# A change to a kernel

A Trainium2 kernel in raw Bass. Each change is traced through the code before it is run; then its result is given, and at the end why.

## The inputs

From the reference program:

~~~python
kernel_name = 'mk_gps_d1_gnn_r8_7035f7'
~~~

The reference program's inputs, by name, type and shape:

~~~text
x: float32 [6250, 256]
src: int32 [100000]
dst: int32 [100000]
edge_type_8: int32 [100000]
L0_gnn_bases: float32 [2, 30, 256, 256]
L0_gnn_coeffs: float32 [2, 8, 30]
L0_gnn_self_loops: float32 [2, 256, 256]
L0_mix_wq: float32 [256, 256]
L0_mix_bq: float32 [256]
L0_mix_wk: float32 [256, 256]
L0_mix_bk: float32 [256]
L0_mix_wv: float32 [256, 256]
L0_mix_bv: float32 [256]
L0_mix_wo: float32 [256, 256]
L0_mix_bo: float32 [256]
L0_ffn_router_w: float32 [32, 256]
L0_ffn_router_b: float32 [32]
L0_ffn_W1: float32 [32, 256, 64]
L0_ffn_b1: float32 [32, 64]
L0_ffn_W2: float32 [32, 64, 256]
L0_ffn_b2: float32 [32, 256]
~~~

## The kernel

This version passes the check below. Parts that the changes do not touch are left out, as marked.

~~~python
from contextlib import ExitStack
import numpy as np
import concourse.bass as bass
from concourse import mybir
F32 = mybir.dt.float32
F32R = mybir.dt.float32r
BF16 = mybir.dt.bfloat16
I32 = mybir.dt.int32
ALU = mybir.AluOpType
ACT = mybir.ActivationFunctionType
AX = mybir.AxisListType
ds = bass.ds
P = 128
N, D = 6250, 256
NB = -(-N // P)
NP = NB * P
LAST = N - (NB - 1) * P
H2 = D // P
NE = 100000
NT = -(-NE // P)
R = 8
NBASE = 30
RW = R + 1
TPG = 4
# ... lines 25 to 28 left out
HALF = 2
ROW = D + 4
SKIP = 1 << 20
XS, XG = 16, 4
WARM = 116
HD = 32
E, HID = 32, 64
MAXT = (NP + E * (P - 1)) // P
EPS = 1e-5
PAD_DST = 8 * N
assert MAXT % XS == 0
def take(eng, sem, n=1):
    eng.wait_ge(sem, n)
    eng.sem_inc(sem, -n)
class Scope:
    def __init__(self, nc, ctx, tag):
        self.nc, self.ctx, self.tag = nc, ctx, tag
    def sb(self, name, shape, dt=F32):
        return self.ctx.enter_context(self.nc.sbuf_tensor(f"{self.tag}_{name}", shape, dt))
    def ps(self, name, shape, dt=F32):
        return self.ctx.enter_context(self.nc.psum_tensor(f"{self.tag}_{name}", shape, dt))
    def sem(self, name):
        return self.nc.alloc_semaphore(f"{self.tag}_{name}")
def blocks_in_twos(eng, step):
    step(0, 0, False)
    with eng.Fori(0, NB // 2) as i:
        step(i * 2 + 1, 1, True)
        step(i * 2 + 2, 0, True)
class Shared:
    def __init__(self, nc, ctx):
        s = Scope(nc, ctx, "g")
        self.xT = s.sb("xT", [P, H2, NP])
        self.dst = s.sb("dst", [P, NTP])
        self.idx = s.sb("idx", [P, NTP], I32)
        self.bound = s.sb("bound", [1, P], I32)
        self.reuse = s.sb("reuse", [1, NG - RG], I32)
        self.iota = s.sb("iota", [P, P])
        self.ident = s.sb("ident", [P, P])
# ... lines 67 to 74 stand in the diff
        dram = lambda name, shape, dt: nc.dram_tensor(name, shape, dt).ap()
        self.table = [dram(f"table{l}", (NP * RW, D), F32) for l in range(2)]
        self.wrel = dram("wrel", (2 * 4 * R, D * D // 4), F32)
        self.bounds = dram("bounds", (P,), I32)
        self.bucket = dram("bucket", (MAXT * P, ROW), F32)
def by_input(ap):
    return ap.rearrange("r (p o) -> p r o", p=D // 4)
def load_weights(eng, g, a, wr, l, sem):
    for h in range(H2):
        for j in range(2):
            at = (l * 4 + 2 * h + j) * R
            eng.dma_start(wr[j * (P // 2):(j + 1) * (P // 2), h, 0:R * D].rearrange("p (r o) -> p r o", r=R),
                          by_input(g.wrel[at:at + R, :])).then_inc(sem, 16)
    eng.dma_start(wr[:, :, R * D:], a["L0_gnn_self_loops"][l].rearrange("(h p) o -> p h o", p=P)).then_inc(sem, 16)
WEIGHTS_IN = 16 * 5
def table_rows(g, l, b):
    return g.table[l][ds(b * (P * RW), P * RW), :].rearrange("(p r) d -> p (r d)", r=RW)
def startup(nc, g, a):
    G = 7
# ... lines 94 to 99 left out
    CH = [(lo, min(lo + 512, RW * D)) for lo in range(0, RW * D, 512)]
    NC = len(CH)
    NPAIR = (NB + 1) // 2
    with ExitStack() as ctx:
        s = Scope(nc, ctx, "pre")
        xs = s.sb("xs", [P, NB, D])
        st = s.sb("st", [P, G, 6])
        mv = s.sb("mv", [P, 2, G, 2])
        sd = s.sb("sd", [P, 2, 2, G])
        eps = s.sb("eps", [P, 1])
# ... lines 110 to 113 left out
        before = s.sb("before", [P, NG - 1])
# ... lines 115 to 126 left out
        rows = xs[:, :, :].rearrange("p b d -> p (b d)")[:, 0:2 * RW * D].rearrange("p (k n) -> p k n", k=2)
# ... lines 128 to 132 left out
        pT = psum[:, 4:6, :].rearrange("p k (j n) -> p (k j) n", j=2)
        x_in = [s.sem(f"x_in{c}") for c in range(NCH)]
        x_pad, io, const_ok, e_in = (s.sem(n) for n in ("x_pad", "io", "const_ok", "e_in"))
        var_ok, std_ok, xn_ok, xT_ps, xT_ok = (s.sem(n) for n in ("var_ok", "std_ok", "xn_ok", "xT_ps", "xT_ok"))
        bi_ok, bi_out, bound_in = (s.sem(n) for n in ("bi_ok", "bi_out", "bound_in"))
# ... lines 138 to 145 left out
        block = ctx.enter_context(nc.Block())
# ... lines 147 to 149 left out
        def _(eng):
# ... lines 151 to 162 left out
            def load(n):
# ... lines 164 to 178 left out
        def _(eng):
            eng.memset(cf[:, :, :], 0.0).then_inc(cf_zero, 1)
            eng.memset(xs[:, NB - 1, :], 0.0).then_inc(x_pad, 1)
            eng.iota(idi[:, :], [[-1, P]], base=0, channel_multiplier=1).then_inc(io, 1)
            eng.iota(iti[:, :], [[1, P]], base=0, channel_multiplier=0).then_inc(io, 1)
            eng.iota(bni[:, :], [[P, NB + 1]], base=0, channel_multiplier=0).then_inc(io, 1)
            eng.iota(b128i[:, :], [[1, 1]], base=0, channel_multiplier=P).then_inc(io, 1)
            eng.iota(uio[:, :], [[1, NG - RG]], base=2, channel_multiplier=0).then_inc(io, 1)
            eng.dma_start(dsti[:, :], a["dst"]).then_inc(e_in, 16)
            eng.dma_start(eti[:, :], a["edge_type_8"]).then_inc(e_in, 16)
            eng.dma_start(srci[:, :], a["src"]).then_inc(e_in, 16)
            eng.dma_start(dl[:, :], a["dst"][P - 1:P, :].to_broadcast([P, NTP])).then_inc(e_in, 16)
            eng.wait_ge(bi_ok, 1)
            eng.dma_start(g.bounds.rearrange("(p c) -> p c", c=1), bi[:, :]).then_inc(bi_out, 16)
            eng.wait_ge(bi_out, 16)
            eng.dma_start(g.bound[:, :], g.bounds.rearrange("(a w) -> a w", a=1)).then_inc(bound_in, 16)
            eng.wait_ge(bound_in, 16)
        @block.vector
        def _(eng):
            V = nc.vector
            def seq(ins):
                ins.then_inc(dve_own, 1)
                take(eng, dve_own)
            def norm(c):
                eng.wait_ge(x_in[c], 16 if c < NCH - 1 else 32)
                for j in range(G):
                    ins = V.bn_stats(st[:, j, :], xs[:, c * G + j, :])
# ... lines 206 to 208 left out
                for j in range(G):
                    ins = V.bn_aggr(mv[:, c % 2, j, :], st[:, j, :])
# ... lines 211 to 213 left out
                for j in range(G):
                    ins = V.tensor_scalar(xs[:, c * G + j, :], xs[:, c * G + j, :], mv[:, c % 2, j, 0:1],
# ... lines 216 to 243 left out
            for h in range(H2):
                eng.wait_ge(split_ok, h + 1)
                ins = V.tensor_tensor(wlow[:, h, :], rows[:, h, :], whigh[:, h, :], ALU.subtract)
# ... lines 247 to 296 left out
            def root(c):
                eng.wait_ge(var_ok, c + 1)
                nc.scalar.activation(sd[:, c % 2, 0, :], mv[:, c % 2, :, 1], ACT.Sqrt, bias=eps[:, :]).then_inc(std_ok, 1)
# ... lines 300 to 347 left out
class Aggregate:
# ... lines 349 to 354 left out
        self.pagg = s.ps("pagg", [P, 2, 512])
# ... lines 356 to 359 left out
        self.agg_ok, self.agg_free = sems["agg_ok"], sems["agg_free"]
# ... lines 361 to 365 left out
    def count(self, eng, between=None):
# ... lines 367 to 371 left out
    def gather(self, eng):
        for q in range(NG):
# ... lines 374 to 377 left out
            for t in range(min(TPG, NT - q * TPG)):
                at = q * TPG + t
# ... lines 380 to 382 left out
    def begin(self, eng):
# ... lines 384 to 386 left out
        if self.l == 0:
            for j in range(RG):
                ins = self.nc.vector.memset(self.ring[:, j, :, D:ROW], 1.0)
            ins.then_inc(self.ring_ok, 1)
    def end(self, eng):
        take(eng, self.agg_free, 2)
        for h in range(HALF):
            take(eng, self.oh_free[h])
    def onehots(self, eng, b, seq):
        n = TPG // HALF
        q0, q1 = self.groups_of(eng, b)
        seq(self.nc.vector.tensor_scalar(self.col[:, :], self.g.iota[:, :], self.g.blockno[:, ds(b, 1)], None, ALU.add))
        with eng.Fori(q0, q1 + 1) as q:
            for h in range(HALF):
                take(eng, self.oh_free[h])
                self.nc.vector.tensor_tensor(self.oh[:, h, :, :], self.col[:, :].unsqueeze(1).to_broadcast([P, n, P]),
                                             self.g.dst[:, ds(q * TPG + h * n, n)].unsqueeze(2).to_broadcast([P, n, P]),
                                             ALU.is_equal).then_inc(self.oh_ok[h], 1)
    def sum(self, eng, b, k):
        nc, g, pagg, n = self.nc, self.g, self.pagg, TPG // HALF
# ... lines 407 to 409 left out
        with eng.Fori(q0, q1 + 1) as q:
            eng.wait_ge(self.groups_in, q + 1)
            for h in range(HALF):
                take(eng, self.oh_ok[h])
                for i in range(n):
                    t = h * n + i
                    mm = nc.tensor.matmul(pagg[:, k, 0:self.width], self.oh[:, h, i, :],
# ... lines 417 to 424 left out
def gnn_first(nc, g, a):
    W = 3
    CW = RW * D // (2 * W)
    with ExitStack() as ctx:
        s = Scope(nc, ctx, "gnn0")
        agg = Aggregate(nc, s, g, 0)
        rows = s.sb("rows", [P, 2, RW * D])
# ... lines 432 to 435 left out
        own = s.sb("own", [P, 2, D])
# ... lines 437 to 440 left out
        cut = s.sb("cut", [P, 2, H2, P])
# ... lines 442 to 446 left out
        mask = s.sb("mask", [P, P])
        ksum = s.sb("ksum", [P, H2])
        zrow = s.sb("zrow", [P, ROW])
        pm = s.ps("pm", [P, W, 512])
        pT = s.ps("pT", [P, 512])
        pk = s.ps("pk", [P, 512])
        pkv = s.ps("pkv", [P, 512])
        wr_in, kv_in, zrow_ok, zeroed = (s.sem(n) for n in ("wr_in", "kv_in", "zrow_ok", "zeroed"))
        xn_ok, xT_ps, high_ok, low_ok, split_ok = (s.sem(n) for n in ("xn_ok", "xT_ps", "high_ok", "low_ok", "split_ok"))
        chunk_ok, chunk_free, rows_ok = (s.sem(n) for n in ("chunk_ok", "chunk_free", "rows_ok"))
        cut_ok, p_ok, p_free, kt_ok, er_ok, kf_ok, kv_done = (s.sem(n) for n in (
            "cut_ok", "p_ok", "p_free", "kt_ok", "er_ok", "kf_ok", "kv_done"))
        own_in = [s.sem(f"own_in{k}") for k in range(2)]
# ... lines 460 to 463 left out
        block = ctx.enter_context(nc.Block())
        @block.sync
        def _(eng):
            ZT = MAXT // XS
            def zeros(q):
                if q % 12 == 6 and q // 12 < XS:
                    c = q // 12
                    eng.dma_start(g.bucket[c * ZT * P:(c + 1) * ZT * P, :].rearrange("(t p) d -> p t d", p=P),
                                  zrow[:, :].unsqueeze(1).to_broadcast([P, ZT, ROW])).then_inc(zeroed, 16)
            load_weights(eng, g, a, rows, 1, wr_in)
            eng.dma_start(wkv[:, :, 0:D], mat("L0_mix_wk")).then_inc(kv_in, 16)
            eng.dma_start(wkv[:, :, D:2 * D], mat("L0_mix_wv")).then_inc(kv_in, 16)
            eng.dma_start(bkv[:, 0:D], row("L0_mix_bk")).then_inc(kv_in, 16)
            eng.dma_start(bkv[:, D:2 * D], row("L0_mix_bv")).then_inc(kv_in, 16)
            eng.wait_ge(zrow_ok, 2)
            agg.count(eng, zeros)
            eng.wait_ge(zeroed, 16 * XS)
            eng.wait_ge(kv_in, 64)
            eng.wait_ge(wr_in, WEIGHTS_IN)
        @block.gpsimd
        def _(eng):
            agg.gather(eng)
        @block.vector
        def _(eng):
            V = nc.vector
            def seq(ins):
                ins.then_inc(dve_own, 1)
                take(eng, dve_own)
            def low_part():
                take(eng, high_ok)
                V.tensor_tensor(low[:, :, :], pT[:, 0:D].rearrange("p (h n) -> p h n", h=H2), high[:, :, :],
                                ALU.subtract).then_inc(low_ok, 1)
            def keys(k):
                take(eng, er_ok)
                V.scalar_tensor_tensor(out=kf[:, k, :], in0=ke[:, k, :], scalar=1.0, in1=kr[:, k, :],
                                       op0=ALU.min, op1=ALU.add).then_inc(kf_ok, 1)
            def finish(b, k):
                take(eng, agg.agg_ok)
                seq(V.tensor_scalar(dm[:, :], agg.pagg[:, k, D:D + 1], 1.0, None, ALU.max))
                seq(V.reciprocal(g.dinv[:, ds(b, 1)], dm[:, :]))
                take(eng, own_in[k], 16)
                seq(V.scalar_tensor_tensor(out=xn[:, :], in0=agg.pagg[:, k, 0:D], scalar=g.dinv[:, ds(b, 1)],
                                           in1=own[:, k, :], op0=ALU.mult, op1=ALU.add))
                eng.sem_inc(agg.agg_free, 1)
                V.tensor_scalar(xn[:, :], xn[:, :], 0.0, None, ALU.max).then_inc(xn_ok, 1)
            def front(k):
                take(eng, p_ok)
                V.tensor_tensor(kt[:, k, :], pk[:, 0:D], bkv[:, 0:D], ALU.add).then_inc(kt_ok, 1)
                V.tensor_tensor(vb[:, k, :, 0:P], pk[:, D:2 * D].rearrange("p (h n) -> p h n", h=H2),
                                bkv[:, D:2 * D].rearrange("p (h n) -> p h n", h=H2), ALU.add).then_inc(p_free, 1)
            def step(b, k, prev):
                agg.onehots(eng, b, seq)
                if prev:
                    low_part()
                    keys(1 - k)
                finish(b, k)
                front(k)
            eng.sem_inc(p_free, 1)
            agg.begin(eng)
# ... lines 523 to 526 left out
            seq(V.memset(mask[:, :], 0.0))
            for h in range(P // HD):
                ins = V.memset(mask[h * HD:(h + 1) * HD, h * HD:(h + 1) * HD], 1.0)
            seq(ins)
            for h in range(H2):
                eng.wait_ge(split_ok, h + 1)
                ins = V.tensor_tensor(wlow[:, h, :], rows[:, h, :], whigh[:, h, :], ALU.subtract)
            ins.then_inc(split_ok, 1)
            eng.wait_ge(kv_in, 64)
            blocks_in_twos(eng, step)
            low_part()
            keys((NB - 1) % 2)
# ... lines 539 to 549 stand in the diff
            def project(k):
                take(eng, cut_ok)
                take(eng, p_free)
                for h in range(H2):
                    mm = nc.tensor.matmul(pk[:, :], cut[:, k, h, :], wkv[:, h, :], start=(h == 0), stop=(h == H2 - 1))
                mm.then_inc(p_ok, 1)
            def outer(k, last=False):
                take(eng, kf_ok)
                n = LAST if last else P
                for h in range(H2):
                    mm = nc.tensor.matmul(pkv[:, h * D:h * D + P + 2], kf[0:n, k, h * P:(h + 1) * P], vb[0:n, k, h, :],
                                          start=False, stop=(last and h == H2 - 1), skip_group_check=True)
                if last:
                    mm.then_inc(kv_done, 1)
            def multiply():
                take(eng, low_ok)
                x, w = (high, low), (whigh, wlow)
                for n in range(2 * W):
                    take(eng, chunk_free)
                    for h in range(H2):
                        for i, j in ((0, 0), (0, 1), (1, 0)):
                            mm = nc.tensor.matmul(pm[:, n % W, 0:CW], x[i][:, h, :], w[j][:, h, n * CW:(n + 1) * CW],
                                                  start=(h == i + j == 0), stop=(h == H2 - 1 and i == 1))
                    mm.then_inc(chunk_ok, 1)
            def step(b, k, prev):
                agg.sum(eng, b, k)
                project(k)
                if prev:
                    outer(1 - k)
                    multiply()
                take(eng, xn_ok)
                for h in range(H2):
                    mm = nc.tensor.transpose(pT[:, h * P:(h + 1) * P], xn[:, h * P:(h + 1) * P], g.ident[:, :])
                mm.then_inc(xT_ps, 1)
# ... lines 584 to 590 left out
            eng.sem_inc(agg.groups_in, -NG)
        @block.scalar
        def _(eng):
            def high_part():
                take(eng, xT_ps)
                nc.scalar.copy(high[:, :, :], pT[:, 0:D].rearrange("p (h n) -> p h n", h=H2)).then_inc(high_ok, 1)
            def store(b, k):
                take(eng, stored[k], 16)
                for n in range(2 * W):
                    take(eng, chunk_ok)
                    ins = nc.scalar.copy(rows[:, k, n * CW:(n + 1) * CW], pm[:, n % W, 0:CW])
                    ins.then_inc(chunk_free if n < 2 * W - 1 else rows_ok, 1)
                take(eng, rows_ok)
                eng.sem_inc(chunk_free, 1)
                eng.dma_start(table_rows(g, 1, b), rows[:, k, :]).then_inc(stored[k], 16)
            def step(b, k, prev):
                if prev:
                    high_part()
                nc.scalar.copy(cut[:, k, :, :], g.xT[:, :, ds(b * P, P)]).then_inc(cut_ok, 1)
                mine = g.table[0][ds(b * (P * RW), P * RW), :].rearrange("(p r) d -> p r d", r=RW)
                eng.dma_start(own[:, k, :], mine[:, R, :]).then_inc(own_in[k], 16)
                if prev:
                    store(b - 1, 1 - k)
                take(eng, kt_ok)
                nc.scalar.activation(ke[:, k, :], kt[:, k, :], ACT.Exp)
                nc.scalar.activation(kr[:, k, :], kt[:, k, :], ACT.Relu).then_inc(er_ok, 1)
            eng.sem_inc(chunk_free, W)
            for k in range(2):
                eng.sem_inc(stored[k], 16)
            eng.wait_ge(wr_in, WEIGHTS_IN)
            for h in range(H2):
                nc.scalar.copy(whigh[:, h, :], rows[:, h, :]).then_inc(split_ok, 1)
            blocks_in_twos(eng, step)
            high_part()
            store(NB - 1, (NB - 1) % 2)
            for k in range(2):
                eng.wait_ge(stored[k], 16)
def gnn_second(nc, g, a, r):
    with ExitStack() as ctx:
        s = Scope(nc, ctx, "gnn1")
        agg = Aggregate(nc, s, g, 1)
        own = s.sb("own", [P, 2, D])
        xb = s.sb("xb", [P, 2, D])
# ... lines 634 to 669 stand in the diff
            eng.dma_start(bq[:, :], a["L0_mix_bq"]).then_inc(q_in, 16)
            eng.dma_start(wo[:, :, :], mat("L0_mix_wo")).then_inc(load, 16)
            eng.dma_start(bo[:, :], a["L0_mix_bo"].rearrange("(o d) -> o d", o=1).to_broadcast([P, D])).then_inc(load, 16)
            eng.dma_start(rw[:, :, :], a["L0_ffn_router_w"].rearrange("(h p) e -> p h e", p=P)).then_inc(load, 16)
            agg.count(eng)
        @block.gpsimd
        def _(eng):
            eng.iota(nodei[:, :], [[P, NB]], base=0, channel_multiplier=1).then_inc(node_ok, 1)
            agg.gather(eng)
        @block.vector
        def _(eng):
            V = nc.vector
# ... lines 682 to 855 stand in the diff
        self.lg = s.sb("lg", [P, NB * E])
def experts(nc, g, a, r, out):
    with ExitStack() as ctx:
        s = Scope(nc, ctx, "exp")
        less = s.sb("less", [P, E, E])
        rank = s.sb("rank", [P, NB * E])
        below = s.sb("below", [P, E])
        rb = s.sb("rb", [P, E])
        mx = s.sb("mx", [P, 2, NB])
        oh = s.sb("oh", [P, NB * E], BF16)
        run = s.sb("run", [P, 2, (NB + 1) * E], BF16)
        tl = s.sb("tl", [1, MAXT, E])
        tri = s.sb("tri", [P, P], BF16)
        one = s.sb("one", [P, P], BF16)
        cnt = s.sb("cnt", [P, 4, E])
        cnti = s.sb("cnti", [P, 2, E], I32)
        pos = s.sb("pos", [P, NB])
# ... lines 873 to 884 stand in the diff
        pT, ph, py = psum[:, 0:2, :], psum[0:HID, 2:4, :], psum[:, 4:6, :]
# ... lines 886 to 892 stand in the diff
        x_in = [s.sem(f"x_in{k}") for k in range(XS // XG)]
        w_in = s.sem("w_in")
        landed = [s.sem(f"landed{k}") for k in range(XS)]
        block = ctx.enter_context(nc.Block())
        cuts = [(lo, min(lo + 512, NB * E)) for lo in range(0, NB * E, 512)]
        def experts_of(eng, t):
            return nc.values_load_multi_w_load_instructions(
                tei[0:1, t:t + XG], engines=[eng.engine], min_val=0, max_val=E - 1,
                skip_runtime_bounds_check_because="a tile's expert is limited to E - 1 when it is made")[1]
        @block.sync
        def _(eng):
            eng.dma_start(rb[:, :], a["L0_ffn_router_b"].rearrange("(o d) -> o d", o=1).to_broadcast([P, E])).then_inc(rb_in, 16)
            eng.dma_start(w1[:, :, :], a["ffn_first"]).then_inc(w_in, 16)
            eng.dma_start(w2[:, :, :], a["ffn_second"]).then_inc(w_in, 16)
            eng.wait_ge(scattered, 16 * NB)
            for c in range(MAXT // XG):
                lo = c * XG % XS
                for u in range(lo, lo + XG):
                    if c * XG >= XS:
                        eng.wait_ge(landed[u], 16 * (c * XG // XS))
                eng.dma_start(xb[:, lo:lo + XG, :], g.bucket[c * XG * P:(c + 1) * XG * P, :].rearrange("(t p) d -> p t d", p=P)
                              ).then_inc(x_in[c % (XS // XG)], 16)
            for k in range(XS):
                eng.wait_ge(landed[k], 16 * (MAXT // XS))
        @block.gpsimd
        def _(eng):
            nc.gpsimd.memset(one[:, :], 1.0).then_inc(one_ok, 1)
            eng.wait_ge(one_ok, 1)
            nc.gpsimd.affine_select(out=tri[:, :], in_=one[:, :], compare_op=ALU.is_gt, fill=0.0, base=0,
                                    pattern=[[1, P]], channel_multiplier=-1).then_inc(one_ok, 1)
            eng.wait_ge(pos_ok, 1)
            for b in range(NB):
                eng.indirect_dma_start(g.bucket[:, :], bass.IndirectOffsetOnAxis(ap=posi[:, b:b + 1], axis=0),
                                       r.x2[:, b, :], None).then_inc(scattered, 16)
                if b == NB - 5:
                    eng.sem_inc(nearly, 1)
            for t in range(MAXT):
                eng.wait_ge(y_ok, t + 1)
                eng.indirect_dma_start(out[:, :], bass.IndirectOffsetOnAxis(ap=xb[:, t % XS, D:D + 1].bitcast(I32), axis=0),
                                       xb[:, t % XS, 0:D], None, bounds_check=N - 1, oob_is_err=False
                                       ).then_inc(landed[t % XS], 16)
        @block.tensor
        def _(eng):
            def turn(t):
                for h in range(H2):
                    mm = nc.tensor.transpose(pT[:, t % 2, h * P:(h + 1) * P], xf[:, t % 8, h * P:(h + 1) * P], g.ident[:, :])
                mm.then_inc(xT_ps, 1)
            def hidden(t):
                for h in range(H2):
                    mm = nc.tensor.matmul(ph[:, t % 2, 0:P], ws[:, t % 4, h * HID:(h + 1) * HID], xT[:, t % 2, h, :],
                                          start=(h == 0), stop=(h == H2 - 1))
                mm.then_inc(h_ps, 1)
# ... lines 945 to 951 left out
            for n, (lo, hi) in enumerate(cuts):
                nc.tensor.matmul(pr[:, n, 0:hi - lo], tri[:, :], oh[:, lo:hi], start=True, stop=False)
                mm = nc.tensor.matmul(pr[:, n, 0:hi - lo], one[:, :], acc[:, lo:hi], start=False, stop=True)
            mm.then_inc(rank_ps, 1)
# ... lines 956 to 959 left out
            eng.wait_ge(nearly, 1)
            for n in range(WARM):
                nc.tensor.matmul(psum[:, 6 + n % 2, :], tri[:, :], run[:, 0, 0:512], start=True, stop=True)
            for t in range(MAXT + 4):
# ... lines 964 to 971 left out
                if t < MAXT:
                    eng.wait_ge(xf_ok, t + 1)
# ... lines 974 to 978 left out
        @block.vector
        def _(eng):
            V = nc.vector
            def seq(ins):
                ins.then_inc(dve_own, 1)
                take(eng, dve_own)
            def norm(t):
                if t % XG == 0:
                    eng.wait_ge(x_in[t % XS // XG], 16 * (t // XS + 1))
                if t >= 8:
                    eng.wait_ge(xT_ps, t - 7)
                x = xb[:, t % XS, :]
                V.tensor_scalar(xf[:, t % 8, :], x[:, 0:D], x[:, D + 1:D + 2], x[:, D + 2:D + 3],
                                ALU.subtract, ALU.mult).then_inc(xf_ok, 1)
            def result(t):
# ... lines 994 to 999 stand in the diff
                                row.unsqueeze(2).to_broadcast([P, E, E]), ALU.is_lt))
            lg, oh_ = (t.rearrange("p (b e) -> p b e", e=E) for t in (r.lg[:, :], oh[:, :]))
# ... lines 1002 to 1007 stand in the diff
            seq(V.tensor_tensor(lg, lg, most(0), ALU.is_equal))
            seq(V.tensor_tensor(lg, lg, every(below[:, :]), ALU.mult))
            seq(V.tensor_reduce(mx[:, 1, :], lg, AX.X, ALU.min))
            seq(V.tensor_tensor(oh_, every(below[:, :]), most(1), ALU.is_equal))
            V.memset(run[:, :, 0:E], 0.0)
            seq(V.tensor_copy(run[:, 0, E:], oh[:, :]))
            for n in range(6):
                old, new, by = run[:, n % 2, :], run[:, 1 - n % 2, :], E << n
                V.tensor_copy(new[:, E:E + by], old[:, E:E + by])
                seq(V.tensor_tensor(new[:, E + by:], old[:, E + by:], old[:, E:-by], ALU.add))
            eng.sem_inc(oh_ok, 1)
            eng.wait_ge(cnt_ps, 1)
            seq(V.tensor_scalar(cnt[:, 0, :], pc[:, 4, 0:E], float(P - 1), None, ALU.add))
# ... lines 1021 to 1023 left out
            seq(V.tensor_tensor(less[:, :, :], less[:, :, :], cnt[:, 1, :].unsqueeze(1).to_broadcast([P, E, E]), ALU.mult))
            seq(V.tensor_reduce(cnt[:, 2, :], less[:, :, :], AX.X, ALU.add))
            seq(V.tensor_scalar(cnt[:, 3, :], cnt[:, 2, :], float(P), None, ALU.mult))
            eng.wait_ge(rank_ps, 1)
            for n, (lo, hi) in enumerate(cuts):
                w = (hi - lo) // E
                ins = V.tensor_tensor(rank[:, lo:hi].rearrange("p (b e) -> p b e", e=E),
                                      pr[:, n, 0:hi - lo].rearrange("p (b e) -> p b e", e=E),
                                      cnt[:, 3, :].unsqueeze(1).to_broadcast([P, w, E]), ALU.add)
            seq(ins)
            eng.sem_inc(bank_ok, 1)
# ... lines 1035 to 1037 left out
            seq(V.tensor_tensor(cnt[:, 0, :], cnt[:, 1, :], cnt[:, 2, :], ALU.add))
            seq(V.tensor_tensor(tl[:, :, :], cnt[0:1, 0, :].unsqueeze(1).to_broadcast([1, MAXT, E]),
                                g.iota[0:1, 0:MAXT].unsqueeze(2).to_broadcast([1, MAXT, E]), ALU.is_le))
            seq(V.tensor_reduce(te[:, :], tl[:, :, :], AX.X, ALU.add))
# ... lines 1042 to 1048 left out
        @block.scalar
        def _(eng):
            def turned(t):
                if t % XG == 0:
                    of.append(experts_of(eng, t))
                if t >= 2:
                    eng.wait_ge(h_ps, t - 1)
                nc.scalar.copy(ws[:, t % 4, :].unsqueeze(1), w1[:, ds(of[-1][t % XG], 1), :])
                eng.wait_ge(xT_ps, t + 1)
                nc.scalar.copy(xT[:, t % 2, :, :], pT[:, t % 2, 0:D].rearrange("p (h n) -> p h n", h=H2)).then_inc(xT_ok, 1)
            def hidden(t):
                if t >= 2:
                    eng.wait_ge(y_ps, t - 1)
# ... lines 1062 to 1067 stand in the diff
            of = []
            for t in range(MAXT + 2):
                if t < MAXT:
                    turned(t)
                if t >= 2:
                    hidden(t - 2)
def program(nc, a, out):
    with ExitStack() as ctx:
# ... lines 1076 to 1116 left out
~~~

## The check

Each version is built for the chip and then run in the instruction-level simulator with its race detector on. The run must end, and the outputs must be finite and agree with the reference within bounds. A version can fail by a data race, a semaphore race, a deadlock, NaN or inf, wrong values, a read of memory that it has not written, or a refusal by the build. The simulator fills memory that was never written with NaN and refuses most reads of bytes that still belong to an earlier tile.

## Change 1, to the kernel above

~~~diff
--- before.py
+++ after.py
@@ -67,8 +67,7 @@
         self.zero = s.sb("zero", [P, P], BF16)
         self.blockno = s.sb("blockno", [P, NB + 1])
         self.dinv = s.sb("dinv", [P, NB])
-        self.kv = s.sb("kv", [P, 2, H2, P])
-        self.kvd, self.ksd = self.kv[:, 0, :, :], self.kv[:, 1, :, :]
+        self.kvn = s.sb("kvn", [P, H2, P + P // HD])
         self.dve_own, self.scattered = s.sem("dve_own"), s.sem("scattered")
         self.agg_sems = {n: s.sem(n) for n in ("groups_in", "gate", "ring_ok", "agg_ok", "agg_free",
                                                *(f"oh_ok{h}" for h in range(HALF)), *(f"oh_free{h}" for h in range(HALF)))}
@@ -539,11 +538,11 @@
             agg.end(eng)
             eng.wait_ge(kv_done, 1)
             for h in range(H2):
-                V.tensor_tensor(g.kvd[:, h, :], pkv[:, h * D:h * D + P], mask[:, :], ALU.mult)
+                V.tensor_tensor(g.kvn[:, h, 0:P], pkv[:, h * D:h * D + P], mask[:, :], ALU.mult)
                 ins = V.tensor_copy(ksum[:, h:h + 1], pkv[:, h * D + P:h * D + P + 1])
             seq(ins)
             for h in range(H2):
-                ins = V.tensor_scalar(g.ksd[:, h, :], mask[:, :], ksum[:, h:h + 1], None, ALU.mult)
+                ins = V.tensor_scalar(g.kvn[:, h, P:], mask[:, 0:P:HD], ksum[:, h:h + 1], None, ALU.mult)
             seq(ins)
         @block.tensor
         def _(eng):
@@ -634,36 +633,40 @@
         sm = s.sb("sm", [P, D])
         xbo = s.sb("xbo", [P, D])
         xf = s.sb("xf", [P, 2, D])
-        xfT = s.sb("xfT", [P, H2, P])
+        on = s.sb("on", [P, 2, D])
+        turned = s.sb("turned", [P, 2 * H2, P])
         rw = s.sb("rw", [P, H2, E])
-        st = s.sb("st", [P, 12])
-        eps = s.sb("eps", [P, 1])
+        st = s.sb("st", [P, 8])
+        rden = s.sb("rden", [P, 2, D // HD])
         nodei = s.sb("nodei", [P, NB], I32)
         wq = s.sb("wq", [P, H2, D])
         wo = s.sb("wo", [P, H2, D])
         bo = s.sb("bo", [P, D])
         bq = s.sb("bq", [P, H2])
-        cut = s.sb("cut", [P, 2, H2, P])
-        qe = s.sb("qe", [P, H2, P])
-        qr = s.sb("qr", [P, H2, P])
+        cut = s.sb("cut", [P, H2, P])
+        qe = s.sb("qe", [P, 2, H2, P])
+        qr = s.sb("qr", [P, 2, H2, P])
         qf = s.sb("qf", [P, 2, H2, P])
-        den = s.sb("den", [P, H2, P])
-        oT = s.sb("oT", [P, H2, P])
-        pT = s.ps("pT", [P, 512])
-        pl = s.ps("pl", [P, 512])
-        pq = s.ps("pq", [P, H2, 2 * P])
-        pnd = s.ps("pnd", [P, 2, 2, H2, P])
-        po = s.ps("po", [P, 512])
+        pT = s.ps("pT", [P, 2 * H2, P])
+        pq = s.ps("pq", [P, 512])
+        pnd = s.ps("pnd", [P, 2, 512])
+        po = s.ps("po", [P, 2, 512])
         q_in, load, node_ok = (s.sem(n) for n in ("q_in", "load", "node_ok"))
-        xT_ps, xfT_ok, var_ok, std_ok, xf_ok, xf_free, lg_ok, lg_free = (s.sem(n) for n in (
-            "xT_ps", "xfT_ok", "var_ok", "std_ok", "xf_ok", "xf_free", "lg_ok", "lg_free"))
-        cut_ok, q_ok, qe_ok, qf_ok, nd_ok, oT_ok, o_ok = (s.sem(n) for n in (
-            "cut_ok", "q_ok", "qe_ok", "qf_ok", "nd_ok", "oT_ok", "o_ok"))
+        projected, queried, grown, copied, normed = (s.sem(n) for n in ("projected", "queried", "grown", "copied", "normed"))
         own_in = [s.sem(f"own_in{k}") for k in range(2)]
-        xb_in = [s.sem(f"xb_in{k}") for k in range(2)]
         dve_own = g.dve_own
+        FIRST, END = -5, NB + 2
+        C = P // HD
         mat = lambda name: a[name].rearrange("(h p) d -> p h d", p=P)
         block = ctx.enter_context(nc.Block())
+        def steps(eng, step):
+            for n in range(FIRST, 4):
+                step(n, n % 2, lambda lag, n=n: 0 <= n + lag < NB)
+            with eng.Fori(0, (NB - 10) // 2) as i:
+                step(i * 2 + 4, 0, lambda lag: True)
+                step(i * 2 + 5, 1, lambda lag: True)
+            for n in range(4 + (NB - 10) // 2 * 2, END + 1):
+                step(n, n % 2, lambda lag, n=n: 0 <= n + lag < NB)
         @block.sync
         def _(eng):
             eng.dma_start(wq[:, :, :], mat("L0_mix_wq")).then_inc(q_in, 16)
@@ -682,174 +685,122 @@
             def seq(ins):
                 ins.then_inc(dve_own, 1)
                 take(eng, dve_own)
-            def feature(k):
-                take(eng, qe_ok)
-                for n in range(H2):
-                    ins = V.tensor_scalar(qr[:, n, :], pq[:, n, 0:P], bq[:, n:n + 1], 0.0, ALU.add, ALU.max)
-                seq(ins)
-                V.scalar_tensor_tensor(out=qf[:, k, :, :], in0=qe[:, :, :], scalar=1.0, in1=qr[:, :, :],
-                                       op0=ALU.min, op1=ALU.add).then_inc(qf_ok, 1)
-            def projected():
-                take(eng, o_ok)
-                seq(V.tensor_tensor(sm[:, :], sm[:, :], po[:, 0:D], ALU.add))
-            def attended(k):
-                take(eng, nd_ok)
-                seq(V.tensor_scalar(den[:, :, :], pnd[:, k, 1, :, :], 1e-6, None, ALU.add))
-                seq(V.reciprocal(den[:, :, :], den[:, :, :]))
-                V.tensor_tensor(oT[:, :, :], pnd[:, k, 0, :, :], den[:, :, :], ALU.mult).then_inc(oT_ok, 1)
-            def finish(b, k):
-                x2 = r.x2[:, ds(b, 1), 0:D].rearrange("p o d -> p (o d)")
-                take(eng, xb_in[k], 16)
-                seq(V.tensor_tensor(xbo[:, :], xb[:, k, :], bo[:, :], ALU.add))
-                seq(V.tensor_tensor(x2, sm[:, :], xbo[:, :], ALU.add))
-                seq(V.bn_stats(st[:, 0:6], x2))
-                V.bn_aggr(st[:, 6:8], st[:, 0:6]).then_inc(var_ok, 1)
-                take(eng, std_ok)
-                seq(V.reciprocal(st[:, 7:8], st[:, 8:9]))
-                take(eng, xf_free)
-                seq(V.tensor_scalar(xf[:, k, :], x2, st[:, 6:7], st[:, 7:8], ALU.subtract, ALU.mult))
-                eng.sem_inc(xf_ok, 1)
-                V.tensor_copy(r.x2[:, ds(b, 1), D + 1:D + 3], st[:, 6:8].unsqueeze(1))
-            def total(b, k):
-                take(eng, agg.agg_ok)
-                take(eng, own_in[k], 16)
-                seq(V.scalar_tensor_tensor(out=sm[:, :], in0=agg.pagg[:, k, 0:D], scalar=g.dinv[:, ds(b, 1)],
-                                           in1=own[:, k, :], op0=ALU.mult, op1=ALU.add))
-                eng.sem_inc(agg.agg_free, 1)
-            def step(b, k, prev=True, more=True):
-                agg.onehots(eng, b, seq)
-                if more:
-                    feature(1 - k)
-                if prev:
-                    projected()
-                attended(k)
-                if prev:
-                    finish(b - 1, 1 - k)
-                total(b, k)
-            eng.sem_inc(xf_free, 2)
+            def heads(ap):
+                return ap.rearrange("p h (c e) -> p h c e", e=HD)
+            def step(n, k, there):
+                j, total, feature, attended = 1 - k, there(-1), there(4), there(2)
+                if there(0):
+                    agg.onehots(eng, n, seq)
+                if there(2) or there(-1):
+                    take(eng, projected)
+                if feature:
+                    take(eng, grown)
+                    ins = V.scalar_tensor_tensor(out=qf[:, k, :, :], in0=qe[:, j, :, :], scalar=1.0, in1=qr[:, j, :, :],
+                                                 op0=ALU.min, op1=ALU.add)
+                if attended:
+                    both = pnd[:, j, 0:H2 * (P + C)].rearrange("p (h w) -> p h w", h=H2)
+                    ins = V.tensor_scalar(rden[:, 0, :].rearrange("p (h c) -> p h c", h=H2), both[:, :, P:P + C], 1e-6, None, ALU.add)
+                if total:
+                    take(eng, agg.agg_ok)
+                    take(eng, own_in[j], 32)
+                    V.scalar_tensor_tensor(out=sm[:, :], in0=agg.pagg[:, j, 0:D], scalar=g.dinv[:, ds(n - 1, 1)],
+                                           in1=own[:, j, :], op0=ALU.mult, op1=ALU.add)
+                    ins = V.tensor_tensor(xbo[:, :], xb[:, j, :], bo[:, :], ALU.add)
+                if attended or total:
+                    seq(ins)
+                if attended:
+                    ins = V.reciprocal(rden[:, 1, :], rden[:, 0, :])
+                if total:
+                    eng.sem_inc(agg.agg_free, 1)
+                    ins = V.tensor_tensor(sm[:, :], sm[:, :], xbo[:, :], ALU.add)
+                if attended or total:
+                    seq(ins)
+                if total:
+                    x2 = r.x2[:, ds(n - 1, 1), 0:D].rearrange("p o d -> p (o d)")
+                    ins = V.tensor_tensor(x2, sm[:, :], po[:, j, 0:D], ALU.add)
+                if attended:
+                    ins = V.tensor_tensor(heads(on[:, k, :].rearrange("p (h w) -> p h w", h=H2)), heads(both[:, :, 0:P]),
+                                          rden[:, 1, :].rearrange("p (h c) -> p h c", h=H2).unsqueeze(3)
+                                          .to_broadcast([P, H2, C, HD]), ALU.mult)
+                if total:
+                    seq(ins)
+                    seq(V.bn_stats(st[:, 0:6], x2))
+                    seq(V.bn_aggr(st[:, 6:8], st[:, 0:6]))
+                    V.tensor_copy(r.x2[:, ds(n - 1, 1), D + 1:D + 3], st[:, 6:8].unsqueeze(1))
+                    ins = V.tensor_scalar(xf[:, k, :], x2, st[:, 6:7], None, ALU.subtract)
+                if feature or attended or total:
+                    ins.then_inc(normed, 1)
             V.memset(r.x2[:, :, D + 3:ROW], 0.0)
             eng.wait_ge(node_ok, 1)
             V.tensor_copy(r.x2[:, :, D:D + 1].bitcast(I32), nodei[:, :].unsqueeze(2))
             agg.begin(eng)
-            seq(V.memset(eps[:, :], EPS))
+            eng.wait_ge(load, 48)
+            steps(eng, step)
+            agg.end(eng)
+        @block.tensor
+        def _(eng):
+            def step(n, k, there):
+                j = 1 - k
+                if there(0):
+                    agg.sum(eng, n, k)
+                if there(3) or there(1) or there(-2):
+                    take(eng, normed)
+                take(eng, copied)
+                if there(0):
+                    for h in range(H2):
+                        mm = nc.tensor.matmul(po[:, k, 0:D], turned[:, h, :], wo[:, h, :], start=(h == 0), stop=(h == H2 - 1))
+                for lag, src, at in ((1, on, 0), (-2, xf, H2)):
+                    if there(lag):
+                        for h in range(H2):
+                            mm = nc.tensor.transpose(pT[:, at + h, :], src[:, j, h * P:(h + 1) * P], g.ident[:, :])
+                if there(0) and not there(3):
+                    mm.then_inc(projected, 1)
+                if there(-3):
+                    for h in range(H2):
+                        mm = nc.tensor.matmul(pq[:, D:D + E], turned[:, H2 + h, :], rw[:, h, :], start=(h == 0), stop=(h == H2 - 1))
+                if there(5):
+                    for o in range(H2):
+                        for h in range(H2):
+                            mm = nc.tensor.matmul(pq[:, o * P:(o + 1) * P], wq[:, h, o * P:(o + 1) * P], cut[:, h, :],
+                                                  start=(h == 0), stop=(h == H2 - 1))
+                mm.then_inc(queried, 1)
+                if there(3):
+                    for h in range(H2):
+                        mm = nc.tensor.matmul(pnd[:, k, h * (P + C):(h + 1) * (P + C)], qf[:, j, h, :], g.kvn[:, h, :],
+                                              start=True, stop=True)
+                    mm.then_inc(projected, 1)
             eng.wait_ge(q_in, 32)
             eng.wait_ge(load, 48)
-            feature(0)
-            step(0, 0, prev=False)
-            with eng.Fori(0, NB // 2 - 1) as i:
-                step(i * 2 + 1, 1)
-                step(i * 2 + 2, 0)
-            step(NB - 2, 1)
-            step(NB - 1, 0, more=False)
-            projected()
-            finish(NB - 1, 0)
-            agg.end(eng)
-        @block.tensor
-        def _(eng):
-            def query(k):
-                take(eng, cut_ok)
-                for n in range(H2):
-                    for h in range(H2):
-                        mm = nc.tensor.matmul(pq[:, n, 0:P], wq[:, h, n * P:(n + 1) * P], cut[:, k, h, :],
-                                              start=(h == 0), stop=(h == H2 - 1))
-                mm.then_inc(q_ok, 1)
-            def attend(k):
-                take(eng, qf_ok)
-                for n in range(H2):
-                    nc.tensor.matmul(pnd[:, k, 0, n, :], g.kvd[:, n, :], qf[:, k, n, :], start=True, stop=True)
-                    mm = nc.tensor.matmul(pnd[:, k, 1, n, :], g.ksd[:, n, :], qf[:, k, n, :], start=True, stop=True)
-                mm.then_inc(nd_ok, 1)
-            def project():
-                take(eng, oT_ok)
-                for h in range(H2):
-                    mm = nc.tensor.matmul(po[:, 0:D], oT[:, h, :], wo[:, h, :], start=(h == 0), stop=(h == H2 - 1))
-                mm.then_inc(o_ok, 1)
-            def logits(k):
-                take(eng, xf_ok)
-                for h in range(H2):
-                    mm = nc.tensor.transpose(pT[:, h * P:(h + 1) * P], xf[:, k, h * P:(h + 1) * P], g.ident[:, :])
-                mm.then_inc(xT_ps, 1)
-                take(eng, xfT_ok)
-                eng.sem_inc(xf_free, 1)
-                take(eng, lg_free)
-                for h in range(H2):
-                    mm = nc.tensor.matmul(pl[:, 0:E], xfT[:, h, :], rw[:, h, :], start=(h == 0), stop=(h == H2 - 1))
-                mm.then_inc(lg_ok, 1)
-            def step(b, k, lag=True, next1=True, next2=True):
-                agg.sum(eng, b, k)
-                if next1:
-                    attend(1 - k)
-                if next2:
-                    query(k)
-                if lag:
-                    logits(k)
-                project()
-            eng.wait_ge(q_in, 32)
-            query(0)
-            attend(0)
-            query(1)
-            eng.wait_ge(load, 48)
-            step(0, 0, lag=False)
-            step(1, 1, lag=False)
-            with eng.Fori(0, (NB - 5) // 2) as i:
-                step(i * 2 + 2, 0)
-                step(i * 2 + 3, 1)
-            step(NB - 3, 0)
-            step(NB - 2, 1, next2=False)
-            step(NB - 1, 0, next1=False, next2=False)
-            logits((NB - 2) % 2)
-            logits((NB - 1) % 2)
+            steps(eng, step)
             eng.sem_inc(agg.groups_in, -NG)
         @block.scalar
         def _(eng):
-            def cut_part(b, k):
-                nc.scalar.copy(cut[:, k, :, :], g.xT[:, :, ds(b * P, P)]).then_inc(cut_ok, 1)
-            def grow():
-                take(eng, q_ok)
-                for n in range(H2):
-                    ins = nc.scalar.activation(qe[:, n, :], pq[:, n, 0:P], ACT.Exp, bias=bq[:, n:n + 1])
-                ins.then_inc(qe_ok, 1)
-            def logits(b):
-                take(eng, xT_ps)
-                nc.scalar.copy(xfT[:, :, :], pT[:, 0:D].rearrange("p (h n) -> p h n", h=H2)).then_inc(xfT_ok, 1)
-                take(eng, lg_ok)
-                nc.scalar.copy(r.lg[:, ds(b * E, E)], pl[:, 0:E]).then_inc(lg_free, 1)
-            def root():
-                take(eng, var_ok)
-                nc.scalar.activation(st[:, 8:9], st[:, 7:8], ACT.Sqrt, bias=eps[:, :]).then_inc(std_ok, 1)
-            def load_rows(b, k, rows=P):
-                mine = g.table[1][ds(b * (P * RW), P * RW), :].rearrange("(p r) d -> p r d", r=RW)
-                eng.dma_start(own[:, k, :], mine[:, R, :]).then_inc(own_in[k], 16)
-                eng.dma_start(xb[0:rows, k, :], a["x"][ds(b * P, rows), :]).then_inc(xb_in[k], 16)
-            def step(b, k, prev=True, lag=True, next2=True, next1=True, rows=P):
-                if next2:
-                    cut_part(b + 2, k)
-                if next1:
-                    grow()
-                if lag:
-                    logits(b - 2)
-                if prev:
-                    root()
-                if next1:
-                    load_rows(b + 1, 1 - k, rows)
-            eng.sem_inc(lg_free, 1)
-            cut_part(0, 0)
-            cut_part(1, 1)
+            def cut_of(n):
+                return nc.scalar.copy(cut[:, :, :], g.xT[:, :, ds(n * P, P)])
+            def step(n, k, there):
+                take(eng, queried)
+                if there(5):
+                    for h in range(H2):
+                        nc.scalar.activation(qe[:, k, h, :], pq[:, h * P:(h + 1) * P], ACT.Exp, bias=bq[:, h:h + 1])
+                        ins = nc.scalar.activation(qr[:, k, h, :], pq[:, h * P:(h + 1) * P], ACT.Relu, bias=bq[:, h:h + 1])
+                    ins.then_inc(grown, 1)
+                if there(-3):
+                    ins = nc.scalar.copy(r.lg[:, ds((n - 3) * E, E)], pq[:, D:D + E])
+                lo, hi = (0 if there(1) else H2), (2 * H2 if there(-2) else H2)
+                if lo < hi:
+                    ins = nc.scalar.copy(turned[:, lo:hi, :], pT[:, lo:hi, :])
+                if there(6):
+                    ins = cut_of(n + 6)
+                if not isinstance(n, int) or n < END:
+                    ins.then_inc(copied, 1)
+                if there(0):
+                    rows = LAST if isinstance(n, int) and n == NB - 1 else P
+                    mine = g.table[1][ds(n * (P * RW), P * RW), :].rearrange("(p r) d -> p r d", r=RW)
+                    eng.dma_start(own[:, k, :], mine[:, R, :]).then_inc(own_in[k], 16)
+                    eng.dma_start(xb[0:rows, k, :], a["x"][ds(n * P, rows), :]).then_inc(own_in[k], 16)
+            cut_of(0).then_inc(copied, 1)
             eng.wait_ge(q_in, 32)
-            eng.wait_ge(node_ok, 1)
-            load_rows(0, 0)
-            grow()
-            step(0, 0, prev=False, lag=False)
-            step(1, 1, lag=False)
-            with eng.Fori(0, (NB - 5) // 2) as i:
-                step(i * 2 + 2, 0)
-                step(i * 2 + 3, 1)
-            step(NB - 3, 0)
-            step(NB - 2, 1, next2=False, rows=LAST)
-            step(NB - 1, 0, next2=False, next1=False)
-            logits(NB - 2)
-            root()
-            logits(NB - 1)
+            steps(eng, step)
 class Routed:
     def __init__(self, s):
         self.x2 = s.sb("x2", [P, NB, ROW])
@@ -873,12 +824,15 @@
         posi = s.sb("posi", [P, NB], I32)
         te = s.sb("te", [1, MAXT])
         tei = s.sb("tei", [1, MAXT], I32)
-        xb = g.xT[:, :, :].rearrange("p h n -> p (h n)")[:, 0:XS * ROW].rearrange("p (t d) -> p t d", d=ROW)
+        eps = s.sb("eps", [P, 1])
+        sd = s.sb("sd", [P, NB, 1])
+        flat = g.xT[:, :, :].rearrange("p h n -> p (h n)")
+        xb = flat[:, 0:XS * ROW].rearrange("p (t d) -> p t d", d=ROW)
         w1 = s.sb("w1", [P, E, H2 * HID + 1])
         w2 = s.sb("w2", [HID + 1, E, D])
         ws = s.sb("ws", [P, 4, H2 * HID + 1])
         xf = s.sb("xf", [P, 8, D])
-        xT = g.kv
+        xT = flat[:, XS * ROW:XS * ROW + 2 * D].rearrange("p (k h n) -> p k h n", k=2, h=H2)
         hT = s.sb("hT", [HID + 1, 2, P])
         psum = s.ps("psum", [P, 8, 512])
         pr, pc = psum, psum
@@ -886,7 +840,7 @@
         acc = run[:, 0, :]
         one_ok, rb_in, oh_ok, cnt_ps, rank_ps, pos_ok, tiles_ok, ones_ok = (s.sem(n) for n in (
             "one_ok", "rb_in", "oh_ok", "cnt_ps", "rank_ps", "pos_ok", "tiles_ok", "ones_ok"))
-        nearly = s.sem("nearly")
+        nearly, eps_ok, std_ok = (s.sem(n) for n in ("nearly", "eps_ok", "std_ok"))
         dve_own, scattered = g.dve_own, g.scattered
         xf_ok, xT_ps, xT_ok, h_ps, h_ok, y_ps, y_ok, bank_ok = (s.sem(n) for n in (
             "xf_ok", "xT_ps", "xT_ok", "h_ps", "h_ok", "y_ps", "y_ok", "bank_ok"))
@@ -994,6 +948,7 @@
                 eng.wait_ge(y_ps, t + 1)
                 x = xb[:, t % XS, 0:D]
                 V.scalar_tensor_tensor(out=x, in0=py[:, t % 2, 0:D], scalar=0.0, in1=x, op0=ALU.max, op1=ALU.add).then_inc(y_ok, 1)
+            V.memset(eps[:, :], EPS).then_inc(eps_ok, 1)
             row = g.iota[:, 0:E]
             V.memset(hT[HID:HID + 1, :, :], 1.0).then_inc(ones_ok, 1)
             seq(V.tensor_tensor(less[:, :, :], row.unsqueeze(1).to_broadcast([P, E, E]),
@@ -1002,6 +957,9 @@
             every = lambda ap: ap.unsqueeze(1).to_broadcast([P, NB, E])
             most = lambda k: mx[:, k, :].unsqueeze(2).to_broadcast([P, NB, E])
             seq(V.tensor_scalar(below[:, :], row, -float(E), None, ALU.add))
+            eng.wait_ge(std_ok, 1)
+            seq(V.reciprocal(r.x2[:, :, D + 2:D + 3], sd[:, :, :]))
+            seq(V.tensor_tensor(lg, lg, r.x2[:, :, D + 2:D + 3].to_broadcast([P, NB, E]), ALU.mult))
             eng.wait_ge(rb_in, 16)
             seq(V.tensor_tensor(lg, lg, every(rb[:, :]), ALU.add))
             seq(V.tensor_reduce(mx[:, 0, :], lg, AX.X, ALU.max))
@@ -1062,6 +1020,8 @@
                 eng.wait_ge(h_ps, t + 1)
                 nc.scalar.activation(hT[0:HID, t % 2, :], ph[:, t % 2, 0:P], ACT.Relu,
                                      bias=ws[0:HID, t % 4, H2 * HID:]).then_inc(h_ok, 1)
+            eng.wait_ge(eps_ok, 1)
+            nc.scalar.activation(sd[:, :, :], r.x2[:, :, D + 2:D + 3], ACT.Sqrt, bias=eps[:, :]).then_inc(std_ok, 1)
             eng.wait_ge(ones_ok, 1)
             eng.wait_ge(tiles_ok, 1)
             eng.wait_ge(w_in, 32)
~~~

### Trace

1. Hunks in order.
- Shared: `g.kv` [P,2,2,128] becomes `g.kvn` [P,2,132].
- gnn_first tail: `kvn[:, h, 0:P]` gets the masked kv, and `kvn[:, h, P:]` gets 4 columns of mask times ksum.
- gnn_second declarations: new `on`, `turned`, `rden`; `qe` and `qr` doubled, `cut` single; `pT`, `pq`, `pnd`, `po` reshaped; semaphores `projected, queried, grown, copied, normed`; both loads on `own_in[k]`.
- gnn_second bodies: vector, tensor and scalar each run `step(n, k, there)` for n = -5..NB+2.
- experts: `eps`, `sd`, `eps_ok`, `std_ok`; `xT` moves into `g.xT`; the reciprocal and logit scaling move here.

2. Constants. N=6250 gives NB=49, LAST=106, END=51. Unrolled n=-5..3, Fori 19 trips of two (4..41), then 42..51. In the Fori the extreme lags are 4-3=1 and 41+6=47, both inside 0..48, so `lambda lag: True` is exact. Parity holds: -5%2=1, 4→0, 42→0.

3. PSUM. pagg 2, pT 4·128 fp32 = 1, pq 1, pnd 2, po 2: 8 banks. Each `pnd[:, k, ...]` use is 2·132=264 columns, inside one bank. The two groups there are each a single start/stop matmul, so the second's bit clear harms nothing. In `pq`, logits finish their h=0,1 group before query starts one, and the four query matmuls close each o before the next.

4. `copied`. `cut_of(0)` gives 1, and scalar steps -5..50 give 56: 57. Tensor takes at -5..51: 57. Tensor n thus follows scalar n-1. Does `ins` always exist and carry only this increment? At n=-5 it is `cut_of(1)`; at 43 and later it is the logits copy or `turned` copy; at 50 it is `turned[:, 2:4]`. Yes.

5. `queried`. Tensor increments at each n, scalar takes at each n. An `mm` exists before it each time: query for -5..43, logits for 3..51. Scalar n follows tensor n.

6. `projected`. Incremented after pnd for n=-3..45, and under `there(0) and not there(3)` for 46..48: 52. Vector takes for n=-2..49: 52. At 46..48 that `mm` is an xf transpose, and `queried` goes on a later logits matmul, so no instruction holds both. Vector n follows tensor n-1.

7. `normed` is incremented by vector -4..49 (54) and taken by tensor -3..50 (54). `grown` is incremented by scalar -5..43 (49) and taken by vector -4..44 (49). Either may stand at 2 for a moment, but one engine raises each in order, so a take of 1 cannot be met out of turn.

8. Attention data, block m. Scalar m-6 writes cut; tensor m-5 queries; scalar m-5 writes `qe[:, k]` and `qr[:, k]`; vector m-4 reads j and writes qf; tensor m-3 reads `qf[:, j]` and writes pnd; vector m-2 reads `pnd[:, j]` and writes on; tensor m-1 transposes; scalar m-1 fills `turned[:, 0:2]`; tensor m writes `po[:, k]`; vector m+1 reads `po[:, j]`. Every lag and parity agrees.

9. Overwrites. qf and on are rewritten two vector steps on, after `projected` of the tensor step that read them: vector -2 rewrites qf[0] after tensor -3. qe is rewritten by scalar n+1 after `queried` of tensor n+1, which took `normed` of vector n. pnd[k] and po[k] are rewritten at tensor n+2, after `normed` of vector n+1. cut and turned are read before `queried` in tensor n, and scalar rewrites them only after it. pT and pq are rewritten at tensor n+1 after `copied`. Concurrent vector reads sit in the other parity's banks.

10. Tail data. Vector n totals n-1, writing xf; tensor n+1 transposes lag -2 = n-1; scalar n+1 copies; tensor n+2 forms logits lag -3 = n-1; scalar n+2 stores lg. Last: block 48 through steps 49, 50, 51, 51. At n=48..50 `lo=H2`, so only the written half of pT is copied.

11. `own_in`. Two DMAs give 32, and `take(eng, own_in[j], 32)` needs all of both. The Trainium skill's DMA page warns that two in-flight transfers sharing one semaphore defeat a partial wait; here the wait is the full sum. Can block n+2 add early? Its DMAs follow scalar n+2's `queried`, hence tensor n+2's `normed` from vector n+1, after that take. Rows 106..127 of xb[0] in block 48 keep finite block 46 data. The removed scalar `node_ok` wait guarded nothing scalar touches.

12. Vector self-hazards. sm and xbo precede a `seq`, reciprocal precedes the next, x2 and on precede the third, then stats are chained. When attended alone (-2..0), on is written after the reciprocal's seq and takes `normed`; the next step's seq on rden[0] passes before rden[1] is rewritten, and the queue is FIFO. No `ins` gets both `dve_own` and `normed`.

13. Deadlock? `onehots(n)` needs tensor `sum(n)`, which at most needs pagg of n-2 freed, done at vector n-1. The total of n-1 comes after `onehots(n)` but needs `sum(n-1)`, not `sum(n)`. Frees number 49 and `agg.end` still takes 2. The lines of begin and sum's head are left out, though their roles did not change.

14. Operands. The on multiply has three free dims (2,4,32), which fits the three-3-D-pattern form of tensor_tensor, with one PSUM input (`both`) and rden in SBUF. The sm and x2 ops also have one PSUM input each. `mask[:, 0:P:HD]` gives 4 columns, one per 32-row head, so columns 128..131 of each h's 132 in pnd are the head denominators.

15. Experts. xT spans words 4160..4671 of 12544, disjoint from xb. eps is written, `eps_ok` waited on, Sqrt reads column D+2 (variance, copied from `st[:, 6:8]`), `std_ok`, then reciprocal rewrites D+2 before `pos_ok` scatters it. Logits of (x-mean) times 1/std precede the bias: the same algebra. wo, bo, rw arrive under `load` 48, bq under `q_in`.

16. Space. Shared shrinks 992 B and experts gains 200 B, so that scope falls. gnn_second grows 523 words against 248 saved, about 1.1 KB; the ring size is left out, so that total cannot be formed.

17. Weighing. No fault is found. The riskiest access is vector's read of pnd and po one step after tensor writes them, closed by `take(eng, projected)` on one side and `take(eng, normed)` on the other. What remains is unseen space and routing sensitivity to rounding. The forecast is a pass.

Verdict before the run: it passes the check (chance of passing: 85 in 100).

### Result

The version passed the check. It also gave the right result on a Trainium2 chip.

## Why change 1 passed

A near version failed with a data race:

~~~text
RaceCondition: Single-core race (core 0)
WRITE(gnn1_turned) without proper synchronization with prior op READ(gnn1_turned) which is PE instruction #4820, but this WRITE is only synchronized with PE instructions through #4817.
Prior Instruction I-13216 :  PE Matmult out=[dt.float32@gnn1_po_set:[[1024, 128], [1, 256]]] in=[dt.float32@gnn1_wo_set:[[512, 128], [1, 256]], dt.float32@gnn1_turned_set:[[512, 128], [1, 128]]] start_tensor_calc=True stop_tensor_calc=False tile_size=(128, 128) tile_position=(0, 0) 
Current Instruction I-14310 : ACT TensorCopy out=[dt.float32@gnn1_turned_set:[[512, 128], [1, 256]]] in=[dt.float32@gnn1_pT_set:[[512, 128], [1, 256]]] 
~~~

From that version to this one:

~~~diff
--- before.py
+++ after.py
@@ -747,8 +747,13 @@
                     take(eng, normed)
                 take(eng, copied)
+                if there(0):
+                    for h in range(H2):
+                        mm = nc.tensor.matmul(po[:, k, 0:D], turned[:, h, :], wo[:, h, :], start=(h == 0), stop=(h == H2 - 1))
                 for lag, src, at in ((1, on, 0), (-2, xf, H2)):
                     if there(lag):
                         for h in range(H2):
                             mm = nc.tensor.transpose(pT[:, at + h, :], src[:, j, h * P:(h + 1) * P], g.ident[:, :])
+                if there(0) and not there(3):
+                    mm.then_inc(projected, 1)
                 if there(-3):
                     for h in range(H2):
@@ -764,8 +769,4 @@
                         mm = nc.tensor.matmul(pnd[:, k, h * (P + C):(h + 1) * (P + C)], qf[:, j, h, :], g.kvn[:, h, :],
                                               start=True, stop=True)
-                if there(0):
-                    for h in range(H2):
-                        mm = nc.tensor.matmul(po[:, k, 0:D], turned[:, h, :], wo[:, h, :], start=(h == 0), stop=(h == H2 - 1))
-                if there(3) or there(0):
                     mm.then_inc(projected, 1)
             eng.wait_ge(q_in, 32)
~~~

The easiest break is the reuse of the single `turned` buffer. Scalar refills it with `turned[:, lo:hi, :]` in every step where `lo < hi`, and its only fresh wait on tensor in that step is `take(eng, queried)`. All tensor reads of `turned` must therefore come before `mm.then_inc(queried, 1)`. In the passing version they do: the `po` matmuls stand right after `take(eng, copied)`, and the `rw` matmuls also precede the increment. Queue order and in-order matmul completion then make `queried` cover them.

In the near version the `po` matmuls came after the `pnd` matmuls, hence after `queried`. The message names that pair: the ACT TensorCopy I-14310 writes `gnn1_turned` from `gnn1_pT`, while PE Matmult I-13216, instruction #4820, reads `gnn1_turned` into `gnn1_po`. The write is ordered only through #4817.

The move leaves `po` published. While `there(3)` holds, the later `pnd` matmul increments `projected`. In steps 46 to 48, the last three with `there(0)`, `there(3)` is false, and the added `if there(0) and not there(3)` puts the increment on a transpose behind the `po` matmuls. The deciding rule, from the message and the code, is that an increment on a matmul covers that matmul and earlier ones on that engine, never later ones. The Trainium skill's TensorE page adds that matmuls complete in program order.

The trace in hindsight. The forecast was right. Step 9 decided it: "cut and turned are read before `queried` in tensor n, and scalar rewrites them only after it". That is exactly the order that the near version lacked. Step 17 named the `pnd` and `po` reads as riskiest rather than `turned`, but step 9 had already closed `turned`. Recounting gives 57 for `copied`, 52 for `projected`, 54 for `normed`, 49 for `grown`, 8 PSUM banks, and 523 words grown against 248 saved. The list "49, 50, 51, 51" in step 10 drops one 50: the five stages of block 48 fall in steps 49, 50, 50, 51 and 51. Steps 13 and 16 leaned on left-out lines, namely the aggregate's begin and sum, and the ring size. The pass settles the doubts about space in the build and about rounding in routing on the tested inputs; the separate chip run also gave the right result.

To carry over. When a software pipeline merges several hand-offs into one semaphore per engine and step, check that every read of a single-buffered tile is issued before the increment which its next writer waits on. When such a read is moved, check as well that its result is still covered by a later increment in the tail steps.
